# A change to a kernel

A Trainium2 kernel in raw Bass. Each change is traced through the code before it is run; then its result is given, and at the end why.

## The inputs

From the reference program:

~~~python
kernel_name = 'mk_prb_d2_jaxref_r4_1a1d88'
~~~

The reference program's inputs, by name, type and shape:

~~~text
L0_attn_x: float32 [8, 512, 256]
L0_attn_Wq: float32 [256, 256]
L0_attn_Wk: float32 [256, 256]
L0_attn_Wv: float32 [256, 256]
L0_attn_Wg: float32 [256, 256]
L0_attn_Wgt: float32 [256, 16]
L0_attn_Wo: float32 [256, 256]
L0_ffn_gate_w: float32 [256, 8]
L0_ffn_w1: float32 [8, 256, 128]
L0_ffn_w2: float32 [8, 128, 256]
L0_ffn_w3: float32 [8, 256, 128]
L1_attn_W_in: float32 [1024, 256]
L1_attn_conv_w: float32 [512, 1, 4]
L1_attn_conv_b: float32 [512]
L1_attn_W_x: float32 [33, 512]
L1_attn_W_dt: float32 [512, 1]
L1_attn_b_dt: float32 [512]
L1_attn_A_log: float32 [512, 16]
L1_attn_D_param: float32 [512]
L1_attn_W_out: float32 [256, 512]
L1_ffn_gamma_light: float32 [256]
L1_ffn_wq_light: float32 [256, 512]
L1_ffn_wkv_light: float32 [256, 1024]
L1_ffn_wo_light: float32 [512, 256]
L1_ffn_q_routing_token: float32 [256]
L1_ffn_kv_routing_token: float32 [256]
L1_ffn_gamma_heavy: float32 [256]
L1_ffn_wq_heavy: float32 [256, 512]
L1_ffn_wkv_heavy: float32 [1024, 256]
L1_ffn_wo_heavy: float32 [512, 256]
~~~

## The kernel

This version passes the check below. Parts that the changes do not touch are left out, as marked.

~~~python
from contextlib import ExitStack
import numpy as np
import concourse.bass as bass
from concourse import mybir
from concourse.alu_op_type import AluOpType as ALU
F32 = mybir.dt.float32
ACT = mybir.ActivationFunctionType
X_AXIS = mybir.AxisListType.X
P = 128
B, T, D = 8, 512, 256
NT = T // P
ND = D // P
H, HD, CH = 16, 16, 64
HG = 4
E, HID = 8, 128
EG = 2
DI, DS, CONV = 512, 16, 4
NB = DI // P
AH, DH = 8, 64
HIDA = AH * DH
NA = HIDA // P
NQ = 256
K_FETCH = NQ * 9 / 8
ROUTE_ITERS = 50
LN_EPS, RMS_EPS = 1e-5, 1e-6
LN_EXP_TABLE = 6
class Own:
    def __init__(self, eng, sem):
        self.eng, self.sem, self.n = eng, sem, 0
# ... lines 30 to 33 left out
    def need(self, n):
        self.eng.wait_ge(self.sem, n)
    def now(self, ins):
        self.need(self(ins))
# ... lines 38 to 40 left out
def mid(ap, n):
    p, a = ap.shape
    return ap.unsqueeze(1).broadcast_to([p, n, a])
def clear(nc, sems):
    nums = [s.num for s in sems.values()]
    nc.gpsimd.sem_clear(range(min(nums), max(nums) + 1))
    nc.all_engine_barrier()
def layer0(nc, x, w, scr, PB, const, load_ln_exp):
    ctx = ExitStack()
    with ctx:
        def sb(name, shape):
            return ctx.enter_context(nc.sbuf_tensor(name, [P, *shape], F32))
# ... lines 53 to 58 left out
        tri, bdmask, before = sb("tri", [CH]), sb("bdmask", [CH]), sb("before", [E, E])
        half = sb("half", [P])
        X, XN, XT = sb("X", [NT, D]), sb("XN", [NT, D]), sb("XT", [ND, T])
# ... lines 62 to 64 left out
        VG, SM = sb("VG", [NT, 2 * D]), sb("SM", [NT, H + E])
        QT, KT = sb("QT", [NT, HG, P]), sb("KT", [NT, HG, P])
# ... lines 67 to 71 left out
        ER = sb("ER", [4, NT, H])
# ... lines 73 to 75 left out
        SG, OGT = sb("SG", [NT, D]), sb("OGT", [ND, T])
        HS, HH, HT = sb("HS", [2, 4, HID]), sb("HH", [2, 4, HID]), sb("HT", [2, 4, P])
# ... lines 78 to 83 left out
        s = {n: ctx.enter_context(nc.semaphore("a_" + n)) for n in names.split()}
# ... lines 85 to 131 left out
        ident = const["ident"]
# ... lines 133 to 177 left out
                def mm(out, lhsT, rhs, start=True, stop=True):
                    return pe.matmul(out, lhsT, rhs, start=start, stop=stop)
# ... lines 180 to 405 left out
                dve.tensor_copy(XT[:, 1], PB[1][:]).then_inc(s["xT_sb"], 1)
# ... lines 407 to 540 left out
def routing(nc, scr, PB, const):
    with ExitStack() as ctx:
        def sb(name, shape):
            return ctx.enter_context(nc.sbuf_tensor(name, [P, *shape], F32))
# ... lines 545 to 547 left out
        s = {n: ctx.enter_context(nc.semaphore("r_" + n)) for n in
             "s_in const_g es_a mins_v part_v r_ps keys_v rows_ps rows_v stored".split()}
        with nc.Block() as block:
# ... lines 551 to 560 left out
            def _(pool):
                pool.memset(first[:], T / K_FETCH).then_inc(s["const_g"], 1)
                pool.memset(kinv[:], 1.0 / K_FETCH).then_inc(s["const_g"], 1)
            @block.scalar
            def _(act):
                act.wait_ge(s["s_in"], 16)
                act.activation(es[:], s0[:], ACT.Exp).then_inc(s["es_a"], 1)
# ... lines 568 to 577 left out
            def _(dve):
                dve.wait_ge(s["es_a"], 1)
                dve.wait_ge(s["const_g"], 2)
                for i in range(1, ROUTE_ITERS + 1):
# ... lines 582 to 588 left out
                    dve.wait_ge(s["mins_v"], i)
                    dve.tensor_reduce(part[:], mins[:], X_AXIS, ALU.add).then_inc(s["part_v"], 1)
                dve.wait_ge(s["rows_ps"], 1)
                dve.tensor_copy(rows[0:B * NT], PB[2][0:B * NT, 0:P]).then_inc(s["rows_v"], 1)
        clear(nc, s)
def merged(*streams):
    at = sorted((i / len(s), n, i) for n, s in enumerate(streams) for i in range(len(s)))
    return [streams[n][i] for _, n, i in at]
def layer1(nc, out, w, scr, PB, const, load_ln_exp):
    SLOTS = 3
    NSC = DS * 2
    TILES = 2 * NT
    ITEMS = 2 * NT + NT * AH
    def tile_of(m):
        return m // 2 if m < 2 * NT else NT + (m - 2 * NT) // AH
    def last_of_tile(m):
        return 0 <= m < ITEMS and (m == ITEMS - 1 or tile_of(m + 1) != tile_of(m))
    STEPS = ITEMS + 7
    ADD_DVE = 3
    def added_by_dve(n):
        return n // 2 % ADD_DVE == 0
    def adds(n, dve):
        return sum(added_by_dve(i) == dve for i in range(n))
    projections = [(kind, what, i) for kind in range(2) for what in "qkv" for i in range(4)]
    proj = [("proj", i) for i in range(len(projections))]
    EARLY = 12
    plan = merged([("scan", n) for n in range(NSC + 2)],
                  proj[EARLY:] + [("att", q) for q in range(STEPS)])
    with ExitStack() as ctx:
        def sb(name, shape):
            return ctx.enter_context(nc.sbuf_tensor(name, [P, *shape], F32))
        Win, Wx, Wout = sb("Win", [ND, 2 * DI]), sb("Wx", [NB, 2 * DS + 1]), sb("Wout", [NB, D])
        cw, cb, Wdt, bdt, Dp = sb("cw", [NB, CONV]), sb("cb", [NB]), sb("Wdt", [NB]), sb("bdt", [NB]), sb("Dp", [NB])
        A = sb("A", [NB, DS])
# ... lines 623 to 625 left out
        before = sb("before1", [T + 3 * P])
        half = sb("half1", [NT])
        X, XN = sb("X1", [NT, D]), sb("XN1", [NT, D])
        XT, XRT = sb("XT1", [ND, T]), sb("XRT", [ND, T])
        XR = sb("XR", [NT, D])
        O, OT = XR[:, 0:2].rearrange("p t d -> p (t d)"), XR[:, 2:4].rearrange("p t d -> p (t d)")
        U, SZ, DEL, DU = (sb(n, [NB, T]) for n in ("U", "SZ", "DEL", "DU"))
        YA = U
        pool_of_probs = sb("probs", [NB * (T + CONV - 1)])
        XP = pool_of_probs[:].rearrange("p (b t) -> p b t", b=NB)
        PR = pool_of_probs[:, 0:2 * T].rearrange("p (a t) -> p a t", a=2)
        PT = pool_of_probs[:, 2 * T:4 * T].rearrange("p (a t) -> p a t", a=2)
        SSM = sb("SSM", [T])
        BC, DTB = sb("BC", [SLOTS, 2, T]), sb("DTB", [T])
        DA, HB2, HC2 = sb("DA", [2, 2, T]), sb("HB", [2, 2, T]), sb("HC", [2, 2, T])
        HB = [HB2[:, 0], HB2[:, 1], XT[:]]
        HC = [HC2[:, 0], HC2[:, 1], XN[:].rearrange("p (j t) d -> p j (t d)", j=2)]
        KR, KC = sb("KR", [T]), sb("KC", [NT])
        ahead, ties, sel = sb("ahead", [NT]), sb("ties", [NT]), sb("sel", [NT])
        ssq, fx = sb("ssq1", [NT]), sb("fx", [NT])
        Q, K, V = ([sb(f"{n}{i}", [4, T]) for i in range(2)] for n in ("Qa", "Ka", "Va"))
        act_junk, KJ = sb("act_junk", [2, D]), HC2[:, 0]
        nmax, sums, rec = sb("nmax", [3, 4]), sb("sums", [TILES, AH]), sb("rec", [TILES, AH])
        names = """w_in own_v own_a own_g x_in xn_in key_in xT_ps xT_sb ssq_a ssq_v pow_g xr_v xrT_ps xrT_sb
            in_ps in_a conv_v u_a sz_a ssm_ps ssm_a ssm_st dt_in pad_g soft_a del_g du_g
            bc_in0 bc_in1 bc_in2 dA_a dbu_g scan_v hc_v skip_v add_v add_g
            pj_ps pj_a pj_v s_ps max_v exp_a pt_ps pt_a av_ps on_v ot_ps ot_a yo_ps yo_v ym_v y_ps x_v stored"""
        s = {n: ctx.enter_context(nc.semaphore("b_" + n)) for n in names.split()}
        loaded = []
        with nc.Block() as block:
# ... lines 656 to 694 left out
            def _(act):
                act.wait_ge(s["w_in"], loaded[0])
                act.activation(A[:], A[:], ACT.Exp).then_inc(s["own_a"], 1)
            @block.vector
            def _(dve):
                own = Own(dve, s["own_v"])
                dve.wait_ge(s["own_a"], 1)
                own(dve.tensor_scalar(A[:], A[:], -1.0, None, ALU.mult))
                for i in range(2):
                    for W in (Wq[i], Wk[i], Wv[i]):
                        for k in range(ND):
                            own(dve.tensor_scalar(W[:, k], W[:, k], gamma[:, i, k:k + 1], None, ALU.mult))
                own.need(own.n)
        clear(nc, s)
        ident = const["ident"]
        with nc.Fori(0, B) as b:
          with nc.Block() as block:
            @block.sync
            def _(sp):
# ... lines 714 to 716 left out
                sp.dma_start(KC[:], scr["key"][bass.ds(b, 1), :, :].rearrange("o p t -> p (o t)")) \
                  .then_inc(s["key_in"], 16)
                sp.dma_start(KR[:], scr["keyrow"][bass.ds(b, 1), :].broadcast_to([P, T])).then_inc(s["key_in"], 16)
                sp.wait_ge(s["ssm_a"], 1)
                sp.dma_start(scr["ssm"][:], SSM[0:2 * DS + 1]).then_inc(s["ssm_st"], 16)
                sp.wait_ge(s["ssm_st"], 16)
                sp.dma_start(DTB[:], scr["ssm"][0:1, :].broadcast_to([P, T])).then_inc(s["dt_in"], 16)
                for st in range(DS):
                    if st >= SLOTS:
                        sp.wait_ge(s["dbu_g"], 2 * (st - SLOTS + 1))
                        sp.wait_ge(s["hc_v"], 2 * (st - SLOTS + 1))
                    sp.dma_start(BC[:, st % SLOTS], scr["ssm"][1 + st:2 * DS + 1:DS, :].unsqueeze(0)
                                 .broadcast_to([P, 2, T])).then_inc(s[f"bc_in{st % SLOTS}"], 16)
                sp.wait_ge(s["x_v"], NT)
                sp.dma_start(out[bass.ds(b, 1), :, :].rearrange("o (t p) d -> p (o t) d", p=P), X[:]) \
                  .then_inc(s["stored"], 16)
                sp.wait_ge(s["stored"], 16)
            def bc_loaded(eng, st):
                eng.wait_ge(s[f"bc_in{st % SLOTS}"], 16 * (st // SLOTS + 1))
            def add_state(eng, n, done):
                st, g = divmod(n, 2)
                eng.wait_ge(s["hc_v"], n + 1)
                if st:
                    dve = added_by_dve(n - 2)
                    eng.wait_ge(s["add_v" if dve else "add_g"], adds(n - 1, dve))
                eng.tensor_tensor(YA[:, 2 * g:2 * g + 2], YA[:, 2 * g:2 * g + 2], HC[n % 3], ALU.add) \
                   .then_inc(s[done], 1)
            @block.gpsimd
            def _(pool):
                pool.memset(XP[:, :, 0:CONV - 1], 0.0).then_inc(s["pad_g"], 1)
                pool.wait_ge(s["ssq_v"], 1)
                pool.tensor_tensor(fx[:], ssq[:], half[:], ALU.pow).then_inc(s["pow_g"], 1)
                pool.wait_ge(s["soft_a"], NB)
                for k in range(NB):
                    pool.tensor_tensor(DEL[:, k], DEL[:, k], DU[:, k], ALU.add).then_inc(s["del_g"], 1)
                for k in range(NB):
                    pool.wait_ge(s["del_g"], k + 1)
                    pool.tensor_tensor(DU[:, k], DEL[:, k], U[:, k], ALU.mult).then_inc(s["du_g"], 1)
                pool.wait_ge(s["du_g"], NB)
                pool.wait_ge(s["skip_v"], NB)
                for n in range(NSC + 2):
                    if n < NSC:
                        st, g = divmod(n, 2)
                        bc_loaded(pool, st)
                        if n >= 3:
                            pool.wait_ge(s["hc_v"], n - 2)
                        pool.tensor_tensor(HB[n % 3], DU[:, 2 * g:2 * g + 2], mid(BC[:, st % SLOTS, 0], 2),
                                           ALU.mult).then_inc(s["dbu_g"], 1)
                    if n >= 2 and not added_by_dve(n - 2):
                        add_state(pool, n - 2, "add_g")
            @block.tensor
            def _(pe):
                def mm(out, lhsT, rhs, start=True, stop=True):
                    return pe.matmul(out, lhsT, rhs, start=start, stop=stop)
                pe.wait_ge(s["xn_in"], 16)
                for t in range(NT):
                    for k in range(ND):
                        q = pe.transpose(PB[k][:, t * P:(t + 1) * P], XN[:, t, k * P:(k + 1) * P], ident[:])
                q.then_inc(s["xT_ps"], 1)
                for n in range(2 * NB):
                    if n == 0:
                        pe.wait_ge(s["xT_sb"], 2)
                    if n >= 4:
                        pe.wait_ge(s["in_a"], n - 3)
                    for k in range(ND):
                        q = mm(PB[4 + n % 4][:], Win[:, k, n * P:(n + 1) * P], XT[:, k], k == 0, k == ND - 1)
                    q.then_inc(s["in_ps"], 1)
                for t in range(NT):
                    pe.wait_ge(s["xr_v"], t + 1)
                    for k in range(ND):
                        q = pe.transpose(PB[2 + k][:, t * P:(t + 1) * P], XR[:, t, k * P:(k + 1) * P], ident[:])
                q.then_inc(s["xrT_ps"], 1)
                pe.wait_ge(s["xrT_sb"], 2)
                def project(i):
                    kind, what, j = projections[i]
                    if i < 4:
                        pe.wait_ge(s["in_a"], 2 * NB)
                    else:
                        pe.wait_ge(s["pj_v" if i % 2 else "pj_a"], (i - 4) // 2 + 1)
                    for k in range(ND):
                        if what == "v":
                            q = mm(PB[2 + i % 4][:], XRT[:, k, j * P:(j + 1) * P], Wv[kind][:, k], k == 0, k == ND - 1)
                        else:
                            W = (Wq if what == "q" else Wk)[kind]
                            q = mm(PB[2 + i % 4][:], W[:, k, j * P:(j + 1) * P], XRT[:, k], k == 0, k == ND - 1)
                    q.then_inc(s["pj_ps"], 1)
                def attend(q):
                    m = q
                    if m < ITEMS:
                        par, bank = m % 2, PB[3 + m % 3]
                        rows = slice(DH * par, DH * (par + 1))
                        if m == 0:
                            pe.wait_ge(s["pj_a"], len(proj) // 2)
                            pe.wait_ge(s["pj_v"], len(proj) // 2)
                        if m >= 3:
                            pe.wait_ge(s["exp_a"], m - 2)
                        if m < 2 * NT:
                            cols = slice(m // 2 * P, (m // 2 + 1) * P)
                            for j in range(4):
                                i = mm(bank[:, j * P:(j + 1) * P], Q[0][rows, j, cols], K[0][rows, j, cols])
                        else:
                            t, h = divmod(m - 2 * NT, AH)
                            i = mm(bank[:], Q[1][rows, h // 2, t * P:(t + 1) * P], K[1][rows, h // 2])
                        i.then_inc(s["s_ps"], 1)
                    m = q - 2
                    if 0 <= m < ITEMS:
                        pe.wait_ge(s["exp_a"], m + 1)
                        if m >= 2:
                            pe.wait_ge(s["pt_a"], m - 1)
                        for j in range(4):
                            i = pe.transpose(PB[6 + m % 2][:, j * P:(j + 1) * P], PR[:, m % 2, j * P:(j + 1) * P],
                                             ident[:])
                        i.then_inc(s["pt_ps"], 1)
                    m = q - 3
                    if 0 <= m < ITEMS:
                        a = tile_of(m)
                        pe.wait_ge(s["pt_a"], m + 1)
                        if a >= 2 and a != tile_of(m - 1):
                            pe.wait_ge(s["on_v"], a - 1)
                        for j in range(4):
                            if m < 2 * NT:
                                h = m % 2 + 2 * j
                                i = mm(PB[1 + a % 2][:, h * DH:(h + 1) * DH], PT[:, m % 2, j * P:(j + 1) * P],
                                       V[0][:, m // 2, h * DH:(h + 1) * DH])
                            else:
                                h = (m - 2 * NT) % AH
                                i = mm(PB[1 + a % 2][:, h * DH:(h + 1) * DH], PT[:, m % 2, j * P:(j + 1) * P],
                                       V[1][:, j, h * DH:(h + 1) * DH], j == 0, j == 3)
                        i.then_inc(s["av_ps"], 1)
                    if last_of_tile(q - 5):
                        a = tile_of(q - 5)
                        pe.wait_ge(s["on_v"], a + 1)
                        if a:
                            pe.wait_ge(s["yo_v"], a)
                        for j in range(NA):
                            i = pe.transpose(PB[0][:, j * P:(j + 1) * P], O[:, j * P:(j + 1) * P], ident[:])
                        i.then_inc(s["ot_ps"], 1)
                    if last_of_tile(q - 6):
                        a = tile_of(q - 6)
                        pe.wait_ge(s["ot_a"], a + 1)
                        for j in range(NA):
                            i = mm(PB[0][:, 0:D], OT[:, j * P:(j + 1) * P], Wo[a // NT][:, j], j == 0, j == NA - 1)
                        i.then_inc(s["yo_ps"], 1)
                for i in range(6):
                    project(i)
                for k in range(NB):
                    pe.wait_ge(s["u_a"], k + 1)
                    q = mm(PB[0][0:2 * DS + 1], Wx[:, k], U[:, k], k == 0, k == NB - 1)
                q.then_inc(s["ssm_ps"], 1)
                for i in range(6, EARLY):
                    project(i)
                for what, i in plan:
                    if what == "proj":
                        project(i)
                    elif what == "att":
                        if i == 0:
                            pe.wait_ge(s["ssm_a"], 1)
                        attend(i)
                pe.wait_ge(s["ym_v"], NB)
                pe.wait_ge(s["yo_v"], TILES)
                for t in range(NT):
                    for k in range(NB):
                        q = mm(PB[t][:, 0:D], DU[:, k, t * P:(t + 1) * P], Wout[:, k], k == 0, k == NB - 1)
                    q.then_inc(s["y_ps"], 1)
            @block.scalar
            def _(act):
                own = Own(act, s["own_a"])
                def project(i):
                    if i % 2:
                        return
                    kind, what, j = projections[i]
                    act.wait_ge(s["pj_ps"], i + 1)
                    dst = {"q": Q, "k": K, "v": V}[what][kind]
                    act.activation(dst[:, j], PB[2 + i % 4][:], ACT.Copy, scale=DH ** -0.5 if what == "q" else 1.0) \
                        .then_inc(s["pj_a"], 1)
                act.wait_ge(s["xT_ps"], 1)
                act.activation(XT[:, 0], PB[0][:], ACT.Copy).then_inc(s["xT_sb"], 1)
                act.wait_ge(s["xn_in"], 16)
                for t in range(NT):
                    if t >= 2:
                        act.wait_ge(s["ssq_a"], t - 1)
                    act.activation(act_junk[:, t % 2], XN[:, t], ACT.Square, accum_out=ssq[:, t:t + 1]) \
                        .then_inc(s["ssq_a"], 1)
                for k in range(NB):
                    act.wait_ge(s["in_ps"], k + 1)
                    act.activation(XP[:, k, CONV - 1:], PB[4 + k][:], ACT.Copy)
                    act.activation(DEL[:, k], PB[4 + k][:], ACT.Identity, bias=cb[:, k:k + 1],
                                   scale=cw[:, k, CONV - 1:CONV]).then_inc(s["in_a"], 1)
                act.wait_ge(s["xrT_ps"], 1)
                act.activation(XRT[:, 0], PB[2][:], ACT.Copy).then_inc(s["xrT_sb"], 1)
                for k in range(NB):
                    act.wait_ge(s["in_ps"], NB + k + 1)
                    act.activation(SZ[:, k], PB[4 + k][:], ACT.Silu).then_inc(s["in_a"], 1)
                for k in range(NB):
                    act.wait_ge(s["conv_v"], k + 1)
                    act.activation(U[:, k], DEL[:, k], ACT.Silu).then_inc(s["u_a"], 1)
                load_ln_exp(act)
                project(0)
                project(2)
                project(4)
                act.wait_ge(s["ssm_ps"], 1)
                act.activation(SSM[0:2 * DS + 1], PB[0][0:2 * DS + 1], ACT.Copy).then_inc(s["ssm_a"], 1)
                for i in range(6, EARLY, 2):
                    project(i)
                act.wait_ge(s["dt_in"], 16)
                act.wait_ge(s["u_a"], NB)
                for k in range(NB):
                    own(act.activation(DEL[:, k], DTB[:], ACT.Abs, bias=bdt[:, k:k + 1], scale=Wdt[:, k:k + 1]))
                    own(act.activation(DU[:, k], DTB[:], ACT.Relu, bias=bdt[:, k:k + 1], scale=Wdt[:, k:k + 1]))
                own.need(own.n)
                own.now(act.activation(DEL[:], DEL[:], ACT.Exp, scale=-1.0))
                for k in range(NB):
                    act.activation(DEL[:, k], DEL[:, k], ACT.Ln, bias=1.0).then_inc(s["soft_a"], 1)
                def decay(n):
                    st, g = divmod(n, 2)
                    if n == 0:
                        act.wait_ge(s["du_g"], NB)
                    if n >= 2:
                        act.wait_ge(s["scan_v"], n - 1)
                    for j in range(2):
                        q = act.activation(DA[:, n % 2, j, 1:], DEL[:, 2 * g + j, 1:], ACT.Exp,
                                           scale=A[:, 2 * g + j, st:st + 1])
                    q.then_inc(s["dA_a"], 1)
                def attend(q):
                    m = q - 1
                    if 0 <= m < ITEMS:
                        act.wait_ge(s["max_v"], m + 1)
                        if m >= 2:
                            act.wait_ge(s["pt_ps"], m - 1)
                        par, bank, a = m % 2, PB[3 + m % 3], tile_of(m)
                        if m < 2 * NT:
                            for j in range(4):
                                i = act.activation(PR[:, par, j * P:(j + 1) * P], bank[:, j * P:(j + 1) * P],
                                                   ACT.Exp, bias=nmax[:, m % 3, j:j + 1],
                                                   accum_out=sums[:, a, par + 2 * j:par + 2 * j + 1])
                        else:
                            h = (m - 2 * NT) % AH
                            i = act.activation(PR[:, par], bank[:], ACT.Exp, bias=nmax[:, m % 3, 0:1],
                                               accum_out=sums[:, a, h:h + 1])
                        i.then_inc(s["exp_a"], 1)
                    m = q - 2
                    if 0 <= m < ITEMS:
                        act.wait_ge(s["pt_ps"], m + 1)
                        if m >= 2:
                            act.wait_ge(s["av_ps"], m - 1)
                        act.activation(PT[:, m % 2], PB[6 + m % 2][:], ACT.Copy).then_inc(s["pt_a"], 1)
                    if last_of_tile(q - 5):
                        act.wait_ge(s["ot_ps"], tile_of(q - 5) + 1)
                        act.activation(OT, PB[0][:], ACT.Copy).then_inc(s["ot_a"], 1)
                for what, i in plan:
                    if what == "proj":
# ... lines 968 to 973 left out
            def _(dve):
                own = Own(dve, s["own_v"])
                dve.wait_ge(s["xT_ps"], 1)
                dve.tensor_copy(XT[:, 1], PB[1][:]).then_inc(s["xT_sb"], 1)
                dve.wait_ge(s["ssq_a"], NT)
                dve.tensor_scalar(ssq[:], ssq[:], 1e-24, None, ALU.max).then_inc(s["ssq_v"], 1)
                dve.wait_ge(s["pow_g"], 1)
                dve.wait_ge(s["xn_in"], 16)
                for t in range(NT):
                    dve.tensor_scalar(XR[:, t], XN[:, t], fx[:, t:t + 1], D ** 0.5, ALU.mult, ALU.mult) \
                        .then_inc(s["xr_v"], 1)
                dve.wait_ge(s["xrT_ps"], 1)
                dve.tensor_copy(XRT[:, 1], PB[3][:]).then_inc(s["xrT_sb"], 1)
                dve.wait_ge(s["pad_g"], 1)
                dve.wait_ge(s["in_a"], NB)
                for c in range(CONV - 1):
                    for k in range(NB):
                        i = dve.scalar_tensor_tensor(out=DEL[:, k], in0=XP[:, k, c:c + T], scalar=cw[:, k, c:c + 1],
                                                     in1=DEL[:, k], op0=ALU.mult, op1=ALU.add)
                        if c == CONV - 2:
                            i.then_inc(s["conv_v"], 1)
                        else:
                            own(i)
                    if c < CONV - 2:
                        own.need(own.n)
                def project(i):
                    if i % 2 == 0:
                        return
                    kind, what, j = projections[i]
                    dve.wait_ge(s["pj_ps"], i + 1)
                    dst = {"q": Q, "k": K, "v": V}[what][kind]
                    if what == "q":
                        q = dve.tensor_scalar(dst[:, j], PB[2 + i % 4][:], DH ** -0.5, None, ALU.mult)
                    else:
                        q = dve.tensor_copy(dst[:, j], PB[2 + i % 4][:])
                    q.then_inc(s["pj_v"], 1)
                for i in range(1, 6, 2):
                    project(i)
                dve.wait_ge(s["key_in"], 32)
                for t in range(NT):
                    own.need(own.n)
                    own(dve.tensor_scalar(KJ[:, 0], KR[:], KC[:, t:t + 1], None, ALU.is_gt, ALU.add,
                                          accum_out=ahead[:, t:t + 1]))
                    own(dve.scalar_tensor_tensor(out=KJ[:, 1], in0=KR[:], scalar=KC[:, t:t + 1],
                                                 in1=before[:, (3 - t) * P:(3 - t) * P + T],
                                                 op0=ALU.is_equal, op1=ALU.mult, accum_out=ties[:, t:t + 1]))
                own.need(own.n)
                own.now(dve.tensor_tensor(ahead[:], ahead[:], ties[:], ALU.add))
                own(dve.tensor_scalar(sel[:], ahead[:], NQ - 0.5, None, ALU.is_lt))
                sel_ready = own.n
                dve.wait_ge(s["x_in"], 16)
                for i in range(7, EARLY, 2):
                    project(i)
                dve.wait_ge(s["du_g"], NB)
                dve.wait_ge(s["ssm_ps"], 1)
                for k in range(NB):
                    dve.tensor_scalar(YA[:, k], U[:, k], Dp[:, k:k + 1], None, ALU.mult).then_inc(s["skip_v"], 1)
                def gate():
                    dve.wait_ge(s["add_v"], adds(NSC, True))
                    dve.wait_ge(s["add_g"], adds(NSC, False))
                    for k in range(NB):
                        dve.tensor_tensor(DU[:, k], YA[:, k], SZ[:, k], ALU.mult).then_inc(s["ym_v"], 1)
                def scan(n):
                    dve.wait_ge(s["dA_a"], n + 1)
                    dve.wait_ge(s["dbu_g"], n + 1)
                    h = HB[n % 3].rearrange("p j t -> p (j t)")
                    dve.tensor_tensor_scan(h, DA[:, n % 2].rearrange("p j t -> p (j t)"), h, 0.0,
                                           ALU.mult, ALU.add).then_inc(s["scan_v"], 1)
                def times_c(n):
                    st = n // 2
# ... lines 1044 to 1051 left out
                def attend(q):
                    m = q
                    if m < ITEMS:
                        dve.wait_ge(s["s_ps"], m + 1)
                        if m >= 3:
                            dve.wait_ge(s["exp_a"], m - 2)
                        if m < 2 * NT:
                            i = dve.tensor_reduce(nmax[:, m % 3], PB[3 + m % 3][:].rearrange("p (j i) -> p j i", j=4),
                                                  X_AXIS, ALU.max, negate=True)
                        else:
                            i = dve.tensor_reduce(nmax[:, m % 3, 0:1], PB[3 + m % 3][:], X_AXIS, ALU.max, negate=True)
                        i.then_inc(s["max_v"], 1)
                    m = q - 4
                    if last_of_tile(m):
                        a = tile_of(m)
                        own.now(dve.reciprocal(rec[:, a], sums[:, a]))
                        if a >= NT:
                            own.now(dve.tensor_scalar(rec[:, a], rec[:, a], sel[:, a - NT:a - NT + 1], None, ALU.mult))
                        dve.wait_ge(s["av_ps"], m + 1)
                        if a:
                            dve.wait_ge(s["ot_ps"], a)
                        dve.tensor_tensor(O.rearrange("p (h d) -> p h d", h=AH),
                                          PB[1 + a % 2][:].rearrange("p (h d) -> p h d", h=AH), bc(rec[:, a], DH),
                                          ALU.mult).then_inc(s["on_v"], 1)
                    if last_of_tile(q - 6):
                        a = tile_of(q - 6)
                        dve.wait_ge(s["yo_ps"], a + 1)
                        if a >= NT:
                            dve.wait_ge(s["yo_v"], a - NT + 1)
                        dve.tensor_tensor(X[:, a % NT], X[:, a % NT], PB[0][:, 0:D], ALU.add).then_inc(s["yo_v"], 1)
                for what, i in plan:
                    if what == "proj":
                        project(i)
                    elif what == "att":
                        attend(i)
                    else:
                        if i < NSC:
                            scan(i)
                        if 0 <= i - 1 < NSC:
                            times_c(i - 1)
                        if 0 <= i - 2 < NSC and added_by_dve(i - 2):
                            add_state(dve, i - 2, "add_v")
                        if i == NSC + 1:
                            gate()
                dve.wait_ge(s["yo_v"], TILES)
                for t in range(NT):
                    dve.wait_ge(s["y_ps"], t + 1)
                    dve.tensor_tensor(X[:, t], X[:, t], PB[t][:, 0:D], ALU.add).then_inc(s["x_v"], 1)
          clear(nc, s)
def build(nc, out, w):
    x = w["L0_attn_x"]
    scr = {
        "x1": nc.dram_tensor("x1_scratch", [B, T, D], F32).ap(),
        "xn2": nc.dram_tensor("xn2_scratch", [B, T, D], F32).ap(),
        "s": nc.dram_tensor("s_scratch", [B, P, NT], F32).ap(),
        "key": nc.dram_tensor("key_scratch", [B, P, NT], F32).ap(),
        "keyrow": nc.dram_tensor("keyrow_scratch", [B, T], F32).ap(),
        "ssm": nc.dram_tensor("ssm_scratch", [2 * DS + 1, T], F32).ap(),
    }
    def load_ln_exp(act):
        act.add_instruction(mybir.InstLoadActFuncSet(name=nc.get_next_instruction_name(), act_func_set_id=LN_EXP_TABLE,
                                                     ins=[], outs=[]))
    with ExitStack() as ctx:
        PB = [ctx.enter_context(nc.psum_tensor(f"bank{i}", [P, 512], F32)) for i in range(8)]
        ident = ctx.enter_context(nc.sbuf_tensor("ident", [P, P], F32))
        made = ctx.enter_context(nc.semaphore("ident_made"))
        with nc.Block() as block:
            @block.gpsimd
            def _(pool):
                pool.memset(ident[:], 0.0).then_inc(made, 1)
                pool.wait_ge(made, 1)
                pool.affine_select(out=ident[:], in_=ident[:], compare_op=ALU.not_equal, fill=1.0, base=0,
                                   pattern=[[-1, P]], channel_multiplier=1).then_inc(made, 1)
                pool.wait_ge(made, 2)
# ... lines 1126 to 1129 left out
_INS = ["L0_attn_x", "L0_attn_Wq", "L0_attn_Wk", "L0_attn_Wv", "L0_attn_Wg", "L0_attn_Wgt", "L0_attn_Wo",
# ... lines 1131 to 1135 left out
_TRANSPOSED = ("L1_attn_W_in", "L1_attn_W_x", "L1_attn_W_out", "L1_ffn_wkv_heavy")
_COLUMNS = ("L1_attn_conv_b", "L1_attn_W_dt", "L1_attn_b_dt", "L1_attn_D_param", "L1_ffn_gamma_light",
            "L1_ffn_gamma_heavy")
def kernel(**inputs):
# ... lines 1140 to 1143 left out
    for name in _INS:
# ... lines 1145 to 1148 left out
        w[name] = nc.dram_tensor(f"in_{name}", a.shape, mybir.dt.from_np(a.dtype), kind="ExternalInput").ap()
    out = nc.dram_tensor("out", (B, T, D), F32, kind="ExternalOutput").ap()
# ... lines 1151 to 1154 left out
~~~

## The check

Each version is built for the chip and then run in the instruction-level simulator with its race detector on. The run must end, and the outputs must be finite and agree with the reference within bounds. A version can fail by a data race, a semaphore race, a deadlock, NaN or inf, wrong values, a read of memory that it has not written, or a refusal by the build. The simulator fills memory that was never written with NaN and refuses most reads of bytes that still belong to an earlier tile.

## Change 1, to the kernel above

~~~diff
--- before.py
+++ after.py
@@ -604,16 +604,18 @@
     def last_of_tile(m):
         return 0 <= m < ITEMS and (m == ITEMS - 1 or tile_of(m + 1) != tile_of(m))
     STEPS = ITEMS + 7
-    ADD_DVE = 3
+    ADD_DVE = 2
+    def out_bank(t):
+        return 3 + (ITEMS - 3 + t // 2) % 3
     def added_by_dve(n):
         return n // 2 % ADD_DVE == 0
     def adds(n, dve):
         return sum(added_by_dve(i) == dve for i in range(n))
     projections = [(kind, what, i) for kind in range(2) for what in "qkv" for i in range(4)]
     proj = [("proj", i) for i in range(len(projections))]
-    EARLY = 12
-    plan = merged([("scan", n) for n in range(NSC + 2)],
-                  proj[EARLY:] + [("att", q) for q in range(STEPS)])
+    LATE = 9
+    others = proj + [("att", q) for q in range(STEPS)]
+    plan = merged([("scan", n) for n in range(NSC + 2)], others[:-LATE]) + others[-LATE:]
     with ExitStack() as ctx:
         def sb(name, shape):
             return ctx.enter_context(nc.sbuf_tensor(name, [P, *shape], F32))
@@ -636,7 +638,8 @@
         PR = pool_of_probs[:, 0:2 * T].rearrange("p (a t) -> p a t", a=2)
         PT = pool_of_probs[:, 2 * T:4 * T].rearrange("p (a t) -> p a t", a=2)
         SSM = sb("SSM", [T])
-        BC, DTB = sb("BC", [SLOTS, 2, T]), sb("DTB", [T])
+        BC = sb("BC", [SLOTS, 2, T])
+        Wxdt = sb("Wxdt", [NB, P])
         DA, HB2, HC2 = sb("DA", [2, 2, T]), sb("HB", [2, 2, T]), sb("HC", [2, 2, T])
         HB = [HB2[:, 0], HB2[:, 1], XT[:]]
         HC = [HC2[:, 0], HC2[:, 1], XN[:].rearrange("p (j t) d -> p j (t d)", j=2)]
@@ -647,7 +650,7 @@
         act_junk, KJ = sb("act_junk", [2, D]), HC2[:, 0]
         nmax, sums, rec = sb("nmax", [3, 4]), sb("sums", [TILES, AH]), sb("rec", [TILES, AH])
         names = """w_in own_v own_a own_g x_in xn_in key_in xT_ps xT_sb ssq_a ssq_v pow_g xr_v xrT_ps xrT_sb
-            in_ps in_a conv_v u_a sz_a ssm_ps ssm_a ssm_st dt_in pad_g soft_a del_g du_g
+            in_ps in_a conv_v u_a ssm_ps ssm_a ssm_st dt_ps z_v abs_a pad_g soft_a del_v du_v wout_v
             bc_in0 bc_in1 bc_in2 dA_a dbu_g scan_v hc_v skip_v add_v add_g
             pj_ps pj_a pj_v s_ps max_v exp_a pt_ps pt_a av_ps on_v ot_ps ot_a yo_ps yo_v ym_v y_ps x_v stored"""
         s = {n: ctx.enter_context(nc.semaphore("b_" + n)) for n in names.split()}
@@ -700,6 +703,8 @@
                 own = Own(dve, s["own_v"])
                 dve.wait_ge(s["own_a"], 1)
                 own(dve.tensor_scalar(A[:], A[:], -1.0, None, ALU.mult))
+                for k in range(NB):
+                    own(dve.tensor_copy(Wxdt[:, k], Wx[:, k, 0:1].broadcast_to([P, P])))
                 for i in range(2):
                     for W in (Wq[i], Wk[i], Wv[i]):
                         for k in range(ND):
@@ -720,17 +725,20 @@
                 sp.wait_ge(s["ssm_a"], 1)
                 sp.dma_start(scr["ssm"][:], SSM[0:2 * DS + 1]).then_inc(s["ssm_st"], 16)
                 sp.wait_ge(s["ssm_st"], 16)
-                sp.dma_start(DTB[:], scr["ssm"][0:1, :].broadcast_to([P, T])).then_inc(s["dt_in"], 16)
                 for st in range(DS):
                     if st >= SLOTS:
                         sp.wait_ge(s["dbu_g"], 2 * (st - SLOTS + 1))
                         sp.wait_ge(s["hc_v"], 2 * (st - SLOTS + 1))
                     sp.dma_start(BC[:, st % SLOTS], scr["ssm"][1 + st:2 * DS + 1:DS, :].unsqueeze(0)
                                  .broadcast_to([P, 2, T])).then_inc(s[f"bc_in{st % SLOTS}"], 16)
-                sp.wait_ge(s["x_v"], NT)
-                sp.dma_start(out[bass.ds(b, 1), :, :].rearrange("o (t p) d -> p (o t) d", p=P), X[:]) \
-                  .then_inc(s["stored"], 16)
-                sp.wait_ge(s["stored"], 16)
+                for t in range(NT):
+                    if t < NT - 1:
+                        sp.wait_ge(s["wout_v"], t + 1)
+                    else:
+                        sp.wait_ge(s["x_v"], 1)
+                    sp.dma_start(out[bass.ds(b, 1), t * P:(t + 1) * P, :].rearrange("o p d -> p (o d)"), X[:, t]) \
+                      .then_inc(s["stored"], 16)
+                sp.wait_ge(s["stored"], 16 * NT)
             def bc_loaded(eng, st):
                 eng.wait_ge(s[f"bc_in{st % SLOTS}"], 16 * (st // SLOTS + 1))
             def add_state(eng, n, done):
@@ -746,22 +754,18 @@
                 pool.memset(XP[:, :, 0:CONV - 1], 0.0).then_inc(s["pad_g"], 1)
                 pool.wait_ge(s["ssq_v"], 1)
                 pool.tensor_tensor(fx[:], ssq[:], half[:], ALU.pow).then_inc(s["pow_g"], 1)
-                pool.wait_ge(s["soft_a"], NB)
-                for k in range(NB):
-                    pool.tensor_tensor(DEL[:, k], DEL[:, k], DU[:, k], ALU.add).then_inc(s["del_g"], 1)
-                for k in range(NB):
-                    pool.wait_ge(s["del_g"], k + 1)
-                    pool.tensor_tensor(DU[:, k], DEL[:, k], U[:, k], ALU.mult).then_inc(s["du_g"], 1)
-                pool.wait_ge(s["du_g"], NB)
-                pool.wait_ge(s["skip_v"], NB)
                 for n in range(NSC + 2):
                     if n < NSC:
                         st, g = divmod(n, 2)
                         bc_loaded(pool, st)
+                        if n < 2:
+                            pool.wait_ge(s["du_v"], 2 * n + 2)
                         if n >= 3:
                             pool.wait_ge(s["hc_v"], n - 2)
                         pool.tensor_tensor(HB[n % 3], DU[:, 2 * g:2 * g + 2], mid(BC[:, st % SLOTS, 0], 2),
                                            ALU.mult).then_inc(s["dbu_g"], 1)
+                    if n == 2:
+                        pool.wait_ge(s["skip_v"], NB)
                     if n >= 2 and not added_by_dve(n - 2):
                         add_state(pool, n - 2, "add_g")
             @block.tensor
@@ -773,19 +777,27 @@
                     for k in range(ND):
                         q = pe.transpose(PB[k][:, t * P:(t + 1) * P], XN[:, t, k * P:(k + 1) * P], ident[:])
                 q.then_inc(s["xT_ps"], 1)
+                pe.wait_ge(s["xT_sb"], 2)
                 for n in range(2 * NB):
-                    if n == 0:
-                        pe.wait_ge(s["xT_sb"], 2)
-                    if n >= 4:
+                    if n == NB:
+                        for t in range(NT):
+                            pe.wait_ge(s["xr_v"], t + 1)
+                            for k in range(ND):
+                                q = pe.transpose(PB[2 + k][:, t * P:(t + 1) * P], XR[:, t, k * P:(k + 1) * P],
+                                                 ident[:])
+                        q.then_inc(s["xrT_ps"], 1)
+                    if n >= NB:
                         pe.wait_ge(s["in_a"], n - 3)
                     for k in range(ND):
                         q = mm(PB[4 + n % 4][:], Win[:, k, n * P:(n + 1) * P], XT[:, k], k == 0, k == ND - 1)
                     q.then_inc(s["in_ps"], 1)
-                for t in range(NT):
-                    pe.wait_ge(s["xr_v"], t + 1)
-                    for k in range(ND):
-                        q = pe.transpose(PB[2 + k][:, t * P:(t + 1) * P], XR[:, t, k * P:(k + 1) * P], ident[:])
-                q.then_inc(s["xrT_ps"], 1)
+                for k in range(NB):
+                    pe.wait_ge(s["u_a"], k + 1)
+                    q = mm(PB[1][0:2 * DS + 1], Wx[:, k], U[:, k], k == 0, k == NB - 1)
+                q.then_inc(s["ssm_ps"], 1)
+                for k in range(NB):
+                    q = mm(PB[0][:], Wxdt[:, k], U[:, k], k == 0, k == NB - 1)
+                q.then_inc(s["dt_ps"], 1)
                 pe.wait_ge(s["xrT_sb"], 2)
                 def project(i):
                     kind, what, j = projections[i]
@@ -857,27 +869,25 @@
                         for j in range(NA):
                             i = mm(PB[0][:, 0:D], OT[:, j * P:(j + 1) * P], Wo[a // NT][:, j], j == 0, j == NA - 1)
                         i.then_inc(s["yo_ps"], 1)
-                for i in range(6):
-                    project(i)
-                for k in range(NB):
-                    pe.wait_ge(s["u_a"], k + 1)
-                    q = mm(PB[0][0:2 * DS + 1], Wx[:, k], U[:, k], k == 0, k == NB - 1)
-                q.then_inc(s["ssm_ps"], 1)
-                for i in range(6, EARLY):
-                    project(i)
+                def scan_out(t):
+                    if t == 0:
+                        pe.wait_ge(s["ym_v"], NB)
+                    pe.wait_ge(s["exp_a"], ITEMS - 2 + t // 2)
+                    for k in range(NB):
+                        q = mm(PB[out_bank(t)][:, t % 2 * D:(t % 2 + 1) * D], DU[:, k, t * P:(t + 1) * P], Wout[:, k],
+                               k == 0, k == NB - 1)
+                    q.then_inc(s["y_ps"], 1)
                 for what, i in plan:
                     if what == "proj":
                         project(i)
                     elif what == "att":
                         if i == 0:
                             pe.wait_ge(s["ssm_a"], 1)
+                            pe.wait_ge(s["z_v"], NB)
                         attend(i)
-                pe.wait_ge(s["ym_v"], NB)
-                pe.wait_ge(s["yo_v"], TILES)
-                for t in range(NT):
-                    for k in range(NB):
-                        q = mm(PB[t][:, 0:D], DU[:, k, t * P:(t + 1) * P], Wout[:, k], k == 0, k == NB - 1)
-                    q.then_inc(s["y_ps"], 1)
+                        if i in (ITEMS, ITEMS + 1):
+                            scan_out(2 * (i - ITEMS))
+                            scan_out(2 * (i - ITEMS) + 1)
             @block.scalar
             def _(act):
                 own = Own(act, s["own_a"])
@@ -889,48 +899,42 @@
                     dst = {"q": Q, "k": K, "v": V}[what][kind]
                     act.activation(dst[:, j], PB[2 + i % 4][:], ACT.Copy, scale=DH ** -0.5 if what == "q" else 1.0) \
                         .then_inc(s["pj_a"], 1)
-                act.wait_ge(s["xT_ps"], 1)
-                act.activation(XT[:, 0], PB[0][:], ACT.Copy).then_inc(s["xT_sb"], 1)
                 act.wait_ge(s["xn_in"], 16)
                 for t in range(NT):
                     if t >= 2:
                         act.wait_ge(s["ssq_a"], t - 1)
                     act.activation(act_junk[:, t % 2], XN[:, t], ACT.Square, accum_out=ssq[:, t:t + 1]) \
                         .then_inc(s["ssq_a"], 1)
+                act.wait_ge(s["xT_ps"], 1)
+                act.activation(XT[:, 0], PB[0][:], ACT.Copy).then_inc(s["xT_sb"], 1)
                 for k in range(NB):
                     act.wait_ge(s["in_ps"], k + 1)
                     act.activation(XP[:, k, CONV - 1:], PB[4 + k][:], ACT.Copy)
                     act.activation(DEL[:, k], PB[4 + k][:], ACT.Identity, bias=cb[:, k:k + 1],
                                    scale=cw[:, k, CONV - 1:CONV]).then_inc(s["in_a"], 1)
                 act.wait_ge(s["xrT_ps"], 1)
-                act.activation(XRT[:, 0], PB[2][:], ACT.Copy).then_inc(s["xrT_sb"], 1)
+                for k in range(ND):
+                    act.activation(XRT[:, k], PB[2 + k][:], ACT.Copy).then_inc(s["xrT_sb"], 1)
+                for k in range(NB):
+                    act.wait_ge(s["conv_v"], k + 1)
+                    act.activation(U[:, k], DEL[:, k], ACT.Silu).then_inc(s["u_a"], 1)
                 for k in range(NB):
                     act.wait_ge(s["in_ps"], NB + k + 1)
                     act.activation(SZ[:, k], PB[4 + k][:], ACT.Silu).then_inc(s["in_a"], 1)
-                for k in range(NB):
-                    act.wait_ge(s["conv_v"], k + 1)
-                    act.activation(U[:, k], DEL[:, k], ACT.Silu).then_inc(s["u_a"], 1)
                 load_ln_exp(act)
-                project(0)
-                project(2)
-                project(4)
                 act.wait_ge(s["ssm_ps"], 1)
-                act.activation(SSM[0:2 * DS + 1], PB[0][0:2 * DS + 1], ACT.Copy).then_inc(s["ssm_a"], 1)
-                for i in range(6, EARLY, 2):
-                    project(i)
-                act.wait_ge(s["dt_in"], 16)
+                act.activation(SSM[0:2 * DS + 1], PB[1][0:2 * DS + 1], ACT.Copy).then_inc(s["ssm_a"], 1)
                 act.wait_ge(s["u_a"], NB)
-                for k in range(NB):
-                    own(act.activation(DEL[:, k], DTB[:], ACT.Abs, bias=bdt[:, k:k + 1], scale=Wdt[:, k:k + 1]))
-                    own(act.activation(DU[:, k], DTB[:], ACT.Relu, bias=bdt[:, k:k + 1], scale=Wdt[:, k:k + 1]))
-                own.need(own.n)
-                own.now(act.activation(DEL[:], DEL[:], ACT.Exp, scale=-1.0))
-                for k in range(NB):
-                    act.activation(DEL[:, k], DEL[:, k], ACT.Ln, bias=1.0).then_inc(s["soft_a"], 1)
+                for g in range(NB // 2):
+                    act.wait_ge(s["z_v"], 2 * g + 2)
+                    e = DEL[:, 2 * g:2 * g + 2]
+                    own.now(act.activation(e, DU[:, 2 * g:2 * g + 2], ACT.Abs))
+                    own.now(act.activation(e, e, ACT.Exp, scale=-1.0))
+                    act.activation(e, e, ACT.Ln, bias=1.0).then_inc(s["soft_a"], 1)
                 def decay(n):
                     st, g = divmod(n, 2)
-                    if n == 0:
-                        act.wait_ge(s["du_g"], NB)
+                    if n < 2:
+                        act.wait_ge(s["del_v"], 2 * n + 2)
                     if n >= 2:
                         act.wait_ge(s["scan_v"], n - 1)
                     for j in range(2):
@@ -978,24 +982,47 @@
                 dve.wait_ge(s["ssq_a"], NT)
                 dve.tensor_scalar(ssq[:], ssq[:], 1e-24, None, ALU.max).then_inc(s["ssq_v"], 1)
                 dve.wait_ge(s["pow_g"], 1)
+                dve.wait_ge(s["x_in"], 16)
                 dve.wait_ge(s["xn_in"], 16)
                 for t in range(NT):
                     dve.tensor_scalar(XR[:, t], XN[:, t], fx[:, t:t + 1], D ** 0.5, ALU.mult, ALU.mult) \
                         .then_inc(s["xr_v"], 1)
-                dve.wait_ge(s["xrT_ps"], 1)
-                dve.tensor_copy(XRT[:, 1], PB[3][:]).then_inc(s["xrT_sb"], 1)
                 dve.wait_ge(s["pad_g"], 1)
-                dve.wait_ge(s["in_a"], NB)
-                for c in range(CONV - 1):
-                    for k in range(NB):
+                for k in range(NB):
+                    dve.wait_ge(s["in_a"], k + 1)
+                    for c in range(CONV - 1):
                         i = dve.scalar_tensor_tensor(out=DEL[:, k], in0=XP[:, k, c:c + T], scalar=cw[:, k, c:c + 1],
                                                      in1=DEL[:, k], op0=ALU.mult, op1=ALU.add)
                         if c == CONV - 2:
                             i.then_inc(s["conv_v"], 1)
                         else:
-                            own(i)
-                    if c < CONV - 2:
-                        own.need(own.n)
+                            own.now(i)
+                dve.wait_ge(s["key_in"], 32)
+                for t in range(NT):
+                    own.need(own.n)
+                    own(dve.tensor_scalar(KJ[:, 0], KR[:], KC[:, t:t + 1], None, ALU.is_gt, ALU.add,
+                                          accum_out=ahead[:, t:t + 1]))
+                    own(dve.scalar_tensor_tensor(out=KJ[:, 1], in0=KR[:], scalar=KC[:, t:t + 1],
+                                                 in1=before[:, (3 - t) * P:(3 - t) * P + T],
+                                                 op0=ALU.is_equal, op1=ALU.mult, accum_out=ties[:, t:t + 1]))
+                own.need(own.n)
+                own.now(dve.tensor_tensor(ahead[:], ahead[:], ties[:], ALU.add))
+                own.now(dve.tensor_scalar(sel[:], ahead[:], NQ - 0.5, None, ALU.is_lt))
+                dve.wait_ge(s["dt_ps"], 1)
+                for k in range(NB):
+                    dve.tensor_scalar(DU[:, k], PB[0][:], Wdt[:, k:k + 1], bdt[:, k:k + 1], ALU.mult, ALU.add) \
+                        .then_inc(s["z_v"], 1)
+                for g in range(NB // 2):
+                    dve.wait_ge(s["soft_a"], g + 1)
+                    pair = slice(2 * g, 2 * g + 2)
+                    dve.scalar_tensor_tensor(out=DEL[:, pair], in0=DU[:, pair], scalar=0.0, in1=DEL[:, pair],
+                                             op0=ALU.max, op1=ALU.add).then_inc(s["del_v"], 2)
+                    dve.wait_ge(s["del_v"], 2 * g + 2)
+                    dve.tensor_tensor(DU[:, pair], DEL[:, pair], U[:, pair], ALU.mult).then_inc(s["du_v"], 2)
+                dve.wait_ge(s["du_v"], NB)
+                for k in range(NB):
+                    dve.tensor_scalar(YA[:, k], U[:, k], Dp[:, k:k + 1], None, ALU.mult).then_inc(s["skip_v"], 1)
+                dve.wait_ge(s["skip_v"], NB)
                 def project(i):
                     if i % 2 == 0:
                         return
@@ -1007,32 +1034,17 @@
                     else:
                         q = dve.tensor_copy(dst[:, j], PB[2 + i % 4][:])
                     q.then_inc(s["pj_v"], 1)
-                for i in range(1, 6, 2):
-                    project(i)
-                dve.wait_ge(s["key_in"], 32)
-                for t in range(NT):
-                    own.need(own.n)
-                    own(dve.tensor_scalar(KJ[:, 0], KR[:], KC[:, t:t + 1], None, ALU.is_gt, ALU.add,
-                                          accum_out=ahead[:, t:t + 1]))
-                    own(dve.scalar_tensor_tensor(out=KJ[:, 1], in0=KR[:], scalar=KC[:, t:t + 1],
-                                                 in1=before[:, (3 - t) * P:(3 - t) * P + T],
-                                                 op0=ALU.is_equal, op1=ALU.mult, accum_out=ties[:, t:t + 1]))
-                own.need(own.n)
-                own.now(dve.tensor_tensor(ahead[:], ahead[:], ties[:], ALU.add))
-                own(dve.tensor_scalar(sel[:], ahead[:], NQ - 0.5, None, ALU.is_lt))
-                sel_ready = own.n
-                dve.wait_ge(s["x_in"], 16)
-                for i in range(7, EARLY, 2):
-                    project(i)
-                dve.wait_ge(s["du_g"], NB)
-                dve.wait_ge(s["ssm_ps"], 1)
-                for k in range(NB):
-                    dve.tensor_scalar(YA[:, k], U[:, k], Dp[:, k:k + 1], None, ALU.mult).then_inc(s["skip_v"], 1)
                 def gate():
                     dve.wait_ge(s["add_v"], adds(NSC, True))
                     dve.wait_ge(s["add_g"], adds(NSC, False))
                     for k in range(NB):
                         dve.tensor_tensor(DU[:, k], YA[:, k], SZ[:, k], ALU.mult).then_inc(s["ym_v"], 1)
+                def scan_out():
+                    dve.wait_ge(s["yo_v"], TILES - 1)
+                    for t in range(NT):
+                        dve.wait_ge(s["y_ps"], t // 2 * 2 + 2)
+                        i = dve.tensor_tensor(X[:, t], X[:, t], PB[out_bank(t)][:, t % 2 * D:(t % 2 + 1) * D], ALU.add)
+                        i.then_inc(s["wout_v"], 1)
                 def scan(n):
                     dve.wait_ge(s["dA_a"], n + 1)
                     dve.wait_ge(s["dbu_g"], n + 1)
@@ -1076,14 +1088,19 @@
                     if last_of_tile(q - 6):
                         a = tile_of(q - 6)
                         dve.wait_ge(s["yo_ps"], a + 1)
-                        if a >= NT:
+                        if a == TILES - 1:
+                            dve.wait_ge(s["wout_v"], NT)
+                        elif a >= NT:
                             dve.wait_ge(s["yo_v"], a - NT + 1)
-                        dve.tensor_tensor(X[:, a % NT], X[:, a % NT], PB[0][:, 0:D], ALU.add).then_inc(s["yo_v"], 1)
+                        i = dve.tensor_tensor(X[:, a % NT], X[:, a % NT], PB[0][:, 0:D], ALU.add)
+                        i.then_inc(s["x_v" if a == TILES - 1 else "yo_v"], 1)
                 for what, i in plan:
                     if what == "proj":
                         project(i)
                     elif what == "att":
                         attend(i)
+                        if i == ITEMS + 3:
+                            scan_out()
                     else:
                         if i < NSC:
                             scan(i)
@@ -1093,10 +1110,6 @@
                             add_state(dve, i - 2, "add_v")
                         if i == NSC + 1:
                             gate()
-                dve.wait_ge(s["yo_v"], TILES)
-                for t in range(NT):
-                    dve.wait_ge(s["y_ps"], t + 1)
-                    dve.tensor_tensor(X[:, t], X[:, t], PB[t][:, 0:D], ALU.add).then_inc(s["x_v"], 1)
           clear(nc, s)
 def build(nc, out, w):
     x = w["L0_attn_x"]
~~~

### Trace

1. Hunks in the diff's order.
   - Plan: `ADD_DVE` 3→2, new `out_bank`, `EARLY` replaced by `LATE = 9`. All 24 projections enter the plan, and its last nine entries stand outside the merge.
   - SBUF: `DTB` removed, `Wxdt` [NB, P] added. Semaphores: dt_ps, z_v, abs_a, del_v, du_v, wout_v added; sz_a, dt_in, del_g, du_g removed.
   - Setup: `Wxdt` filled by Vector.
   - sync: DTB load removed, four output DMAs per batch.
   - Pool: softplus work removed, du_v and skip_v waits moved.
   - PE: xrT transposes moved to n == NB; Wx product into PB[1]; Wxdt product into PB[0]; `scan_out` in banks 4 and 5.
   - Scalar: Squares first, both XRT halves, U before SZ, softplus per pair.
   - Vector: conv per k, `sel` before softplus, new DEL/DU work, `scan_out`, x_v for tile 7 only.

2. Space and Wxdt. DTB was 512 fp32 and Wxdt is 4*128 = 512 fp32, so the total is unchanged. `Wx[:, k, 0:1].broadcast_to([P, P])` makes all 128 output rows the dt row of Wx. Vector follows own_a there, as its reads of Wq do; what loaded[0] counts is in omitted lines. The setup ends with `own.need(own.n)`.

3. PE's early banks. PB[0] and PB[1] held the XN transposes, and `pe.wait_ge(s["xT_sb"], 2)` precedes reuse. For n = 4..7, `in_a` >= 1..4 frees banks 4..7. Projections 0..3 use banks 2..5: xrT_sb 2 frees 2 and 3, in_a 8 frees 4 and 5. PB[1] is next written by attention and PB[0] by the O transposes; both follow att 0's waits on ssm_a 1 and z_v 4. These close.

4. Softplus. Scalar waits z_v 2, then 4; Abs, Exp and Ln on a pair are joined by `own.now`; soft_a reaches 1, then 2. Vector waits soft_a g+1, adds max(DU, 0) into DEL, raises del_v by 2, waits for it, then writes DU. `decay(0)` waits del_v 2 and `decay(1)` del_v 4; Pool waits du_v 2 and 4. In-place YA = U*Dp follows du_v 4 and, through dt_ps, PE's last U read. Shapes are [P, 2, 512] throughout the pair operations. The Trainium skill gives compute increments as 1 and does not say that 2 is refused.

5. Adds with ADD_DVE = 2. States 0, 2, 4... go to Vector, odd ones to Pool. n = 2 (Pool) waits add_v >= adds(1, True) = 1; n = 4 (Vector) waits add_g >= adds(3, False) = 1; n = 31 (Pool) waits add_v >= adds(30, True) = 16, all of Vector's adds. Each names n-2's count. Pool's first add is n = 2, behind skip_v. Does HB[2] = XT collide with the input products? Pool's n = 0 wait on du_v comes after dt_ps, which PE raises after those products, so no.

6. Plan order. ITEMS = 40, STEPS = 47, so `others` has 71 entries; 62 are merged with 34 scan entries, and att 38..46 follow with no scan entry among them. Gate (scan 33) thus precedes att 38. PE, Scalar and Vector follow one order: PE's att 40 waits ym_v 4, which Vector has already issued. No cycle appears.

7. scan_out banks. out_bank(0), out_bank(1) = 3 + 37%3 = 4; out_bank(2), out_bank(3) = 5. PE waits exp_a 38 and 39, so items 37 and 38 have left those banks. Vector waits y_ps 2 or 4, so both halves of a bank are done before its read. The second group's first_mm clears only bits, and the first group is finished.

8. X and output. Vector's scan_out, after att 43, waits yo_v 7; tile 6 (last m = 31) adds at q = 37. Tile 7 waits wout_v 4 and raises x_v. The sync DMAs wait wout_v 1, 2, 3 and x_v 1, then stored 64. Those bytes are ordered.

9. With the scan entries gone from the tail, which waits did they lend to attention? In Vector's attend, `own.now(dve.reciprocal(rec[:, a], sums[:, a]))` runs at q - 4 and precedes `dve.wait_ge(s["av_ps"], m + 1)`. The sums come from Scalar's `accum_out=sums[:, a, h:h + 1]`. The only earlier order is `dve.wait_ge(s["exp_a"], m - 2)`, inside `if m < ITEMS`.
   - Middle tile 6: last m = 31, q = 35. There m = 35 waits exp_a 33, so items 0..32 are done; enough.
   - Last tile 7: items 32..39, q = 43. Since 43 >= 40, the first block is skipped. The last such wait was at q = 39, exp_a >= 37, which covers items 0..36 only.

10. Is there another edge before q = 43? At q = 39 Vector waits s_ps 40; PE issues score 39 first in attend(39), behind exp_a 37 (its wait for m-2, and attend(38)'s transpose of item 36). Nothing newer follows from that. Vector at q = 40, 41, 42: no score; q-4 = 36, 37, 38 and q-6 = 34, 35, 36 are not last of a tile. So it waits on nothing. scan_out stands after `attend(i)` for i = 43, too late, as is av_ps 40.

11. Did the old plan have the edge? It had 34 scan against 59 other entries. Att 40 lay at 52/59 = 0.881, scan 30 at 30/34 = 0.882, scan 31 at 0.912, att 43 at 55/59 = 0.932. Scan 30 waits dA_a 31, and Scalar, which the Trainium skill gives as strict FIFO, issued decay(30) after att 40's Exp of item 39 (the plan loop's other branches are partly omitted, but decay belongs at scan entries). That put all eight sums before the reciprocal. With LATE = 9 every decay precedes att 38, whose Exp is item 37, so the edge is gone.

12. Conflict: Scalar's writes of sums[:, 7, 5], [.., 6], [.., 7] (items 37..39) against Vector's read of sums[:, 7, 0:8]. Item 39's Exp starts only after Vector's own max at q = 39, and Vector then goes straight to the reciprocal, so the read really is early. In the first batch some of those words may be unwritten, which could also show as NaN or an unwritten read.

13. Weighing: banks, softplus, adds and stores close. The tile 7 reciprocal is unordered with Scalar's accumulator writes on every schedule. A race detector should report this as a data race on `sums`; NaN or an unwritten read is the alternative label. The forecast is a data race.

Verdict before the run: it fails with a data race (chance of passing: 5 in 100).

### Result

The version read memory that it had not written, or went out of bounds.

~~~text
RuntimeError: Attempt to read data for sbuf tensor sums (id: 131) accessed memory that's partially uninitialized
~~~

## Trying a fix

Steps 9, 10 and 12 found this: the message's partly uninitialized `sums` fits tile 7's `dve.reciprocal(rec[:, a], sums[:, a])`, read before Scalar's last sums. The repair must supply `exp_a` >= m + 1 before that read; placed there, it serves every tile without depending on the plan.

~~~diff
--- before.py
+++ after.py
@@ -1077,4 +1077,5 @@
                     if last_of_tile(m):
                         a = tile_of(m)
+                        dve.wait_ge(s["exp_a"], m + 1)
                         own.now(dve.reciprocal(rec[:, a], sums[:, a]))
                         if a >= NT:
~~~

For tile 7 the wait is `exp_a` >= 40, so all eight sums are written before the reciprocal. Scalar's item 39 needs `max_v` 40 and `pt_ps` 38, both reachable without Vector's att 43, so no cycle arises. No count or space changes. What the fault hid is the end of the batch: Vector's `scan_out`, tile 7's `x_v`, the four stores and the next batch. Those trace cleanly, though left-out lines keep some doubt. Chance of passing: 88 in 100.

The patched version passed the check.

The run confirms that ordering the sums before the reciprocal lets this version pass; the patched version was not run on a chip. The patch cures the fault. For tiles 0 to 6 the wait already made for `m - 2` covers the new one, so it adds order only at tile 7 and gives up no part of the change. Moving the `av_ps` wait ahead of the reciprocal would also order it, through PE and `pt_a`.

## Why change 1 failed

The rule, from the Trainium skill's overview: engines run in parallel and synchronize only through semaphores, so a read of another engine's output needs a wait that covers its last producer. Before the change, scan 30's `dA_a` wait likely gave tile 7 that cover; `decay` belongs to scan entries, in partly left-out lines. A chip would be harmed (not run): the reciprocal could take unwritten or previous-batch sums.

The trace in hindsight. Steps 9 to 12 reached the right line, and the counts of steps 9 and 10 hold. Step 13 went wrong in ranking the label: "A race detector should report this as a data race on `sums`". It did not follow the first batch in time.

Step 12 already held the answer. Item 39's Exp can start only after Vector's max at q = 39, and Vector then has no wait before the reciprocal. In batch 0 the read therefore comes ahead of the write, and the bytes it touches have no earlier batch's values.

The check as printed lists "a read of memory that it has not written" as its own failure. That label deserved first rank instead of the place of an alternative. The patched version passed, and no run showed a second fault.

To carry over. When a change strips one stream's entries from the tail of an interleaved schedule, check for each tail read which wait covers its last producers, especially where waits sit under a bound such as `if m < ITEMS`. If the read precedes the first-ever write of those bytes, rank the unwritten read ahead of the race.
